# A change to a kernel

A Trainium2 kernel in raw Bass for eight cores. Each change is traced through the code before it is run; then its result is given, and at the end why.

## The inputs

From the reference program:

~~~python
kernel_name = 'mk_sandwich_d1_jaxref_1024_8283ee'
def setup_inputs(seed: int = 0):
    np.random.seed(seed)
    _w = jnp.asarray
    def _L0_attn_setup():
        import jax, jax.numpy as jnp
        import numpy as np
        D_MODEL = 1024
        N_HEADS = 16
        HEAD_DIM = 64
        WINDOW = 512
        ROPE_BASE = 10000.0
        def _rope_tables(L, hd, dtype):
            inv_freq = 1.0 / ROPE_BASE ** (jnp.arange(0, hd, 2, dtype=jnp.float32) / hd)
            freqs = jnp.arange(L, dtype=jnp.float32)[:, None] * inv_freq[None, :]
            cos = jnp.repeat(jnp.cos(freqs), 2, axis=-1).astype(dtype)
            sin = jnp.repeat(jnp.sin(freqs), 2, axis=-1).astype(dtype)
            return (cos, sin)
        def _rotate_half(x):
            x1 = x[..., ::2]
            x2 = x[..., 1::2]
            return jnp.stack((-x2, x1), axis=-1).reshape(x.shape)
        key = jax.random.key(seed)
        k1, k2, k3 = jax.random.split(key, 3)
        x = jax.random.normal(k1, (1, 4096, D_MODEL), jnp.float32)
        w_qkv = jax.random.normal(k2, (D_MODEL, 3 * D_MODEL), jnp.float32) * 0.02
        w_out = jax.random.normal(k3, (D_MODEL, D_MODEL), jnp.float32) * 0.02
        return {'x': x, 'w_qkv': w_qkv, 'w_out': w_out}
    _L0_attn_in = _L0_attn_setup()
    def _L0_ffn_setup():
        import jax, jax.numpy as jnp
        import numpy as np
        DIM = 1024
        def _reference_tuple_inner(x, W_r, W_k, W_v, mu_r, mu_k):
            B, T, C = x.shape
            x_prev = jnp.concatenate([jnp.zeros((B, 1, C), x.dtype), x[:, :-1, :]], axis=1)
            xr = mu_r * x + (1.0 - mu_r) * x_prev
            xk = mu_k * x + (1.0 - mu_k) * x_prev
            r = jax.nn.sigmoid(jnp.einsum('btc,dc->btd', xr, W_r))
            k = jnp.einsum('btc,dc->btd', xk, W_k)
            k_act = jnp.square(jax.nn.relu(k))
            out = r * jnp.einsum('btc,dc->btd', k_act, W_v)
            new_state = x[:, -1, :]
            return (out, new_state)
        key = jax.random.key(seed)
        ks = jax.random.split(key, 6)
        B, T, C = (8, 2048, DIM)
        x = jax.random.normal(ks[0], (B, T, C), dtype=jnp.float32)
        s = 1.0 / np.sqrt(C)
        W_r = jax.random.uniform(ks[1], (C, C), jnp.float32, -s, s)
        W_k = jax.random.uniform(ks[2], (C, C), jnp.float32, -s, s)
        W_v = jax.random.uniform(ks[3], (C, C), jnp.float32, -s, s)
        mu_r = jax.random.uniform(ks[4], (C,), jnp.float32)
        mu_k = jax.random.uniform(ks[5], (C,), jnp.float32)
        return {'x': x, 'W_r': W_r, 'W_k': W_k, 'W_v': W_v, 'mu_r': mu_r, 'mu_k': mu_k}
    _L0_ffn_in = _L0_ffn_setup()
    _d = {
        "L0_attn_x": _L0_attn_in["x"],
        "L0_attn_w_qkv": _L0_attn_in["w_qkv"],
        "L0_attn_w_out": _L0_attn_in["w_out"],
        "L0_ffn_W_r": _L0_ffn_in["W_r"],
        "L0_ffn_W_k": _L0_ffn_in["W_k"],
        "L0_ffn_W_v": _L0_ffn_in["W_v"],
        "L0_ffn_mu_r": _L0_ffn_in["mu_r"],
        "L0_ffn_mu_k": _L0_ffn_in["mu_k"],
    }
    _x0 = _d["L0_attn_x"]
    _d["L0_attn_x"] = jax.random.normal(jax.random.fold_in(jax.random.key(seed), 1), (4, 4096, 1024), dtype=_x0.dtype)
    del _x0
    return _d
~~~

## The kernel

This version passes the check below. Parts that the changes do not touch are left out, as marked.

~~~python
import numpy as np
import ml_dtypes
import concourse.bass as bass
import concourse.mybir as mybir
from concourse.bass_utils import run_bass_kernel_spmd
from contextlib import ExitStack
F32 = mybir.dt.float32
BF16 = mybir.dt.bfloat16
AF = mybir.ActivationFunctionType
ALU = mybir.AluOpType
AX = mybir.AxisListType
bfloat16 = ml_dtypes.bfloat16
D = 1024
NH = 16
HD = 64
EXT = 2560
NT = 20
QT0 = 3
NQ = NT - QT0
OUT_T = 2048
MASKV = -1e30
EPS = 1e-5
R = 8
RP = 6
SEMS = (
    "setup", "consts_on", "wk", "wv", "wq", "wo", "wff",
    "xA", "xB", "tabA", "tabB", "resA", "resB", "spA", "spB",
    "mv1", "rstd1", "xln", "mm", "emptyA", "emptyB", "nat",
    "sc", "mx", "nm", "rowE", "rowO", "st", "ex", "msk", "av", "oev",
    "mv2", "rstd2", "nb2", "t1n", "x2",
    "ld0", "ld1", "ld2", "ld3", "ld4", "ld5", "ld6", "ld7", "mv3", "rstd3", "xl2", "x2T", "mix", "mm2", "relu", "kact", "sg1", "sg2", "sig",
    "ff", "mv4", "rstd4", "nb4", "t2", "ob",
    "store0", "store1", "store2", "store3", "store4", "store5", "store6", "store7",
)
SLOT = {"x": 0, "k0": 1, "k1": 3, "q0": 5, "kt": 6, "q1": 7, "m": 28, "v0": 9, "qt": 10, "v1": 11,
        "ot": 54, "w0": 55, "w1": 57}
ALL_TILES = ("x", "k0", "k1", "kt", "v0", "v1")
S_OFF = 12
ST_OFF = 30
AV_LAG = 3
N_FIRST = -40
N_LAST = 20 * (NT - 1) + 64
def tile_at(n, off, first):
    t, rest = divmod(n - off, 20)
    return t if rest == 0 and first <= t < NT else None
def mm_units():
    order = []
    for n in range(N_FIRST, N_LAST):
        for kind, off in SLOT.items():
            t = tile_at(n, off, 0 if kind in ALL_TILES else QT0)
            if t is not None:
                order.append((kind, t))
    return {u: i for i, u in enumerate(order)}
MMI = mm_units()
def mm_no(kind, t):
    return MMI[(kind, t)] + 1
def pair_no(t, p):
    return (t - QT0) * 8 + p
def unit_at(n, lag):
    t, u = divmod(n - ST_OFF - lag, 20)
    g, kb = divmod(u, 5)
    if not QT0 <= t < NT or (t == QT0 and kb == 0):
        return None
    return t, g, kb
def unit_no(t, g, kb):
    if t == QT0:
        return g * 4 + kb - 1
    return 16 + (t - QT0 - 1) * 20 + g * 5 + kb
def mask_no(t, g, kb):
    if t == QT0:
        return g
    return 4 + (t - QT0 - 1) * 8 + g * 2 + (1 if kb == 4 else 0)
def group_no(t, g):
    return (t - QT0) * 4 + g
def rope_no(t, i):
    if t < QT0:
        return 2 * t + i
    return 6 + 4 * (t - QT0) + i
def build_nc():
    nc = bass.Bass("TRN2", target_bir_lowering=False)
    d_x = nc.dram_tensor("x_ext", [EXT, D], F32, kind="ExternalInput").ap()
    d_wqkv = nc.dram_tensor("wqkv", [D, 3 * D], F32, kind="ExternalInput").ap()
    d_wout = nc.dram_tensor("wout", [D, D], F32, kind="ExternalInput").ap()
    d_wr = nc.dram_tensor("wr", [D, D], F32, kind="ExternalInput").ap()
    d_wk = nc.dram_tensor("wk", [D, D], F32, kind="ExternalInput").ap()
    d_wv = nc.dram_tensor("wv", [D, D], F32, kind="ExternalInput").ap()
    d_tabs = nc.dram_tensor("tabs", [128, EXT], F32, kind="ExternalInput").ap()
    d_mus = nc.dram_tensor("mus", [128, 16], F32, kind="ExternalInput").ap()
    d_consts = nc.dram_tensor("consts", [128, 8], F32, kind="ExternalInput").ap()
    d_ident = nc.dram_tensor("ident", [128, 128], BF16, kind="ExternalInput").ap()
    d_mq = nc.dram_tensor("mq", [128, 5 * 640], BF16, kind="ExternalInput").ap()
    d_out = nc.dram_tensor("out", [OUT_T, D], F32, kind="ExternalOutput").ap()
    d_spill = nc.dram_tensor("x2spill", [NQ * 128, D], F32, kind="Internal").ap()
    es = ExitStack()
    S = {n: es.enter_context(nc.semaphore(n)) for n in SEMS}
    nums = sorted(h.num for h in S.values())
    rng = range(nums[0], nums[-1] + 1)
    assert len(nums) == len(rng)
    nc.all_engine_barrier()
    nc.gpsimd.dma_reset(rng)
    nc.gpsimd.sem_clear(rng)
    nc.all_engine_barrier()
    with es:
        consts = es.enter_context(nc.sbuf_tensor("sb_consts", [128, 8], F32))
        mus = es.enter_context(nc.sbuf_tensor("sb_mus", [128, 16], F32))
        ident = es.enter_context(nc.sbuf_tensor("sb_ident", [128, 128], BF16))
        wbig = es.enter_context(nc.sbuf_tensor("wbig", [128, 24 * 1024], BF16))
        CE = consts[:, 2:3]
        CH = consts[:, 3:4]
        CHALO = consts[:, 5:6]
        def wslice(base, c, lo, n):
            return wbig[:, base * 8192 + c * 1024 + lo:base * 8192 + c * 1024 + lo + n]
        with ExitStack() as p1:
            def sb(name, shape, dt):
                return p1.enter_context(nc.sbuf_tensor(name, shape, dt))
            wout_b = sb("wout_b", [128, 8 * 1024], BF16)
            kE = sb("kE", [128, 8192], BF16)
            kO = sb("kO", [128, 8192], BF16)
            v_aug = sb("v_aug", [128, R * 16 * 65], BF16)
            qE = sb("qE", [128, 2048], BF16)
            qO = sb("qO", [128, 2048], BF16)
            xb = sb("xb", [128, 2048], F32)
            tabs = sb("sb_tabs", [128, 256], F32)
            xln = sb("xln", [128, 2048], BF16)
# ... lines 125 to 135 left out
            junk = sb("junk", [128, 1280], BF16)
            nmf = sb("nmf", [128, 128], F32)
            nmb = sb("nmb", [128, 256], BF16)
            mT = sb("mT", [128, 128], BF16)
            rl = sb("rl", [128, 4], F32)
            st1 = sb("st1", [128, 32], F32)
            st2 = sb("st2", [128, 32], F32)
            PS = p1.enter_context(nc.psum_tensor("PS", [128, 4096], F32))
            PSf = PS.ap()
            PSb = PS.ap().bitcast(BF16)
            def mm_col(kind, t):
                return 3072 + (MMI[(kind, t)] % 2) * 512
            def empty_sem(kind, t):
                return S["emptyA"] if MMI[(kind, t)] % 2 == 0 else S["emptyB"]
            def empty_cnt(kind, t):
                return MMI[(kind, t)] // 2 + 1
            def wait_bank(pe, kind, t):
                i = MMI[(kind, t)]
                if i >= 2:
                    pe.wait_ge(S["emptyA"] if i % 2 == 0 else S["emptyB"], i // 2)
            def xsem(t):
                return S["xA"] if t % 2 == 0 else S["xB"]
            def tabsem(t):
                return S["tabA"] if t % 2 == 0 else S["tabB"]
            def ressem(t):
                return S["resA"] if t % 2 == 0 else S["resB"]
            def spsem(t):
                return S["spA"] if t % 2 == 0 else S["spB"]
            def odd_even_cnt(t, first):
                return 16 * ((t - first) // 2 + 1)
            def x_tile(t):
                return xb[:, (t % 2) * 1024:(t % 2) * 1024 + 1024]
            def x2_tile(t):
                return x2s[:, (t % 2) * 1024:(t % 2) * 1024 + 1024]
            def stat(tab, t, k, n):
                return tab[:, (t % 2) * 16 + k:(t % 2) * 16 + k + n]
            def s_pieces(t, odd):
                blocks = [kb for kb in range(5) if not (t == QT0 and kb == 0)]
                pieces = []
                for kb in blocks:
                    col = (896 if odd else 0) + kb * 128
                    slot = (t - 4 + kb) % R
                    if pieces:
                        kb0, col0, n0 = pieces[-1]
                        if col0 // 512 == col // 512 and (t - 4 + kb0) % R + n0 == slot:
                            pieces[-1] = (kb0, col0, n0 + 1)
                            continue
                    pieces.append((kb, col, 1))
                return pieces
            def sync_p1(sync):
                for dst, src in ((consts, d_consts), (mus, d_mus), (ident, d_ident), (mqs, d_mq)):
                    sync.dma_start(out=dst[:], in_=src).then_inc(S["setup"], 16)
                for n in range(N_FIRST, N_LAST):
# ... lines 189 to 194 left out
                    if t is not None:
                        if t >= 2:
                            done = "k1" if t - 2 < QT0 else "q1"
                            sync.wait_ge(empty_sem(done, t - 2), empty_cnt(done, t - 2))
                        sync.dma_start(out=tabs[:, (t % 2) * 128:(t % 2) * 128 + 128],
# ... lines 200 to 206 left out
                    if t is not None:
                        par = (t % 2) * 1024
                        sync.wait_ge(empty_sem("m", t), empty_cnt("m", t))
                        sync.dma_start(out=bass.AP(qE, 64 * 2048 + par, [[2048, 1], [128, 8], [1, 128]]),
                                       in_=mT[64:72, :]).then_inc(S["rowE"], 16)
                        sync.dma_start(out=bass.AP(qO, par, [[2048, 1], [128, 8], [1, 128]]),
                                       in_=mT[0:8, :]).then_inc(S["rowO"], 16)
                    t = tile_at(n, 63, QT0)
                    if t is not None:
                        sync.wait_ge(S["x2"], t - QT0 + 1)
                        sync.dma_start(out=d_spill[(t - 3) * 128:(t - 2) * 128, :], in_=x2_tile(t)).then_inc(spsem(t), 16)
            def transposes(pe, kind, t, src, base):
                col = 2 * mm_col(kind, t)
                for c in range(8):
                    last = pe.transpose(PSb[:, col + c * 128:col + (c + 1) * 128],
                                        src[:, base + c * 128:base + (c + 1) * 128], ident[:])
                last.then_inc(S["mm"], 1)
            def product(pe, kind, t, lhs, lbase, base, lo):
                col = mm_col(kind, t)
                for c in range(8):
                    last = pe.matmul(PSf[:, col:col + 512], lhs[:, lbase + c * 128:lbase + (c + 1) * 128],
                                     wslice(base, c, lo, 512), start=(c == 0), stop=(c == 7))
                last.then_inc(S["mm"], 1)
            def tensor_p1(pe):
                pe.wait_ge(S["setup"], 64)
                pe.wait_ge(S["consts_on"], 2)
                for n in range(N_FIRST, N_LAST):
                    unit = unit_at(n, 0)
                    if unit is not None:
                        t, g, kb = unit
                        no = unit_no(t, g, kb)
                        if g == 0 and kb == (1 if t == QT0 else 0):
                            pe.wait_ge(S["rowE"], 16 * (t - QT0 + 1))
                            pe.wait_ge(S["rowO"], 16 * (t - QT0 + 1))
                        if no >= 2:
                            pe.wait_ge(S["ex"], no - 1)
                        for i in range(4):
                            kk, qq = (kO, qO) if i % 2 else (kE, qE)
                            p = 2 * g + i // 2
                            kc = p * 1024 + ((t - 4 + kb) % R) * 128
                            qc = (t % 2) * 1024 + p * 128
                            last = pe.matmul(PSf[:, 1536 + (no % 2) * 512 + i * 128:1536 + (no % 2) * 512 + (i + 1) * 128],
                                             kk[:, kc:kc + 128], qq[:, qc:qc + 128], start=True, stop=True)
                        last.then_inc(S["st"], 1)
                    t = tile_at(n, SLOT["x"], 0)
                    if t is not None:
                        wait_bank(pe, "x", t)
                        pe.wait_ge(S["xln"], t + 1)
                        transposes(pe, "x", t, xln, (t % 2) * 1024)
                    t = tile_at(n, SLOT["k0"], 0)
                    if t is not None:
                        if t == 0:
                            pe.wait_ge(S["wk"], 64)
                        wait_bank(pe, "k0", t)
                        pe.wait_ge(empty_sem("x", t), empty_cnt("x", t))
                        product(pe, "k0", t, xlt, (t % 2) * 1024, 1, 0)
                    t = tile_at(n, SLOT["k1"], 0)
                    if t is not None:
                        wait_bank(pe, "k1", t)
                        product(pe, "k1", t, xlt, (t % 2) * 1024, 1, 512)
                    t = tile_at(n, SLOT["q0"], QT0)
                    if t is not None:
                        if t == QT0:
                            pe.wait_ge(S["wq"], 64)
                        wait_bank(pe, "q0", t)
                        product(pe, "q0", t, xlt, (t % 2) * 1024, 0, 0)
                    t = tile_at(n, SLOT["kt"], 0)
                    if t is not None:
                        wait_bank(pe, "kt", t)
                        pe.wait_ge(S["nat"], rope_no(t, 1) + 1)
                        transposes(pe, "kt", t, knat, 0)
                    t = tile_at(n, SLOT["q1"], QT0)
                    if t is not None:
                        wait_bank(pe, "q1", t)
                        product(pe, "q1", t, xlt, (t % 2) * 1024, 0, 512)
                    t = tile_at(n, SLOT["m"], QT0)
                    if t is not None:
                        wait_bank(pe, "m", t)
                        pe.wait_ge(S["nm"], t - QT0 + 1)
                        col = 2 * mm_col("m", t)
                        pe.transpose(PSb[:, col:col + 128], nmb[:, (t % 2) * 128:(t % 2) * 128 + 128],
                                     ident[:]).then_inc(S["mm"], 1)
                    t = tile_at(n, SLOT["v0"], 0)
                    if t is not None:
                        if t == 0:
                            pe.wait_ge(S["wv"], 64)
                        wait_bank(pe, "v0", t)
                        product(pe, "v0", t, xlt, (t % 2) * 1024, 2, 0)
                    t = tile_at(n, SLOT["qt"], QT0)
                    if t is not None:
                        wait_bank(pe, "qt", t)
                        pe.wait_ge(S["nat"], rope_no(t, 3) + 1)
                        transposes(pe, "qt", t, qnat, 0)
                    t = tile_at(n, SLOT["v1"], 0)
                    if t is not None:
                        wait_bank(pe, "v1", t)
                        product(pe, "v1", t, xlt, (t % 2) * 1024, 2, 512)
                    t = tile_at(n, SLOT["ot"], QT0)
                    if t is not None:
                        wait_bank(pe, "ot", t)
                        pe.wait_ge(S["oev"], group_no(t, 3) + 1)
                        transposes(pe, "ot", t, onat, 0)
                    for h, kind in enumerate(("w0", "w1")):
                        t = tile_at(n, SLOT[kind], QT0)
                        if t is not None:
                            if t == QT0:
                                pe.wait_ge(S["wo"], 64)
                            wait_bank(pe, kind, t)
                            pe.wait_ge(empty_sem("ot", t), empty_cnt("ot", t))
                            col = mm_col(kind, t)
                            for c in range(8):
                                last = pe.matmul(PSf[:, col:col + 512], oTs[:, c * 128:(c + 1) * 128],
                                                 wout_b[:, c * 1024 + h * 512:c * 1024 + h * 512 + 512],
                                                 start=(c == 0), stop=(c == 7))
                            last.then_inc(S["mm"], 1)
                    for p in range(8):
                        t = tile_at(n, S_OFF + 2 * p, QT0)
                        if t is not None:
                            if p == 0:
                                pe.wait_ge(empty_sem("kt", t), empty_cnt("kt", t))
                                pe.wait_ge(empty_sem("qt", t), empty_cnt("qt", t))
                            if pair_no(t, p) > 0:
                                pe.wait_ge(S["mx"], pair_no(t, p))
                            qc = (t % 2) * 1024 + p * 128
                            for odd in range(2):
                                kk, qq = (kO, qO) if odd else (kE, qE)
                                for kb, col, nb in s_pieces(t, odd):
                                    kc = p * 1024 + ((t - 4 + kb) % R) * 128
                                    last = pe.matmul(PSf[:, col:col + nb * 128], qq[:, qc:qc + 128],
                                                     kk[:, kc:kc + nb * 128], start=True, stop=True)
                            last.then_inc(S["sc"], 1)
                    unit = unit_at(n, AV_LAG)
                    if unit is not None:
                        t, g, kb = unit
                        no = unit_no(t, g, kb)
                        first = kb == (1 if t == QT0 else 0)
                        if kb == 4 or (kb == 0 and t > QT0):
                            pe.wait_ge(S["msk"], mask_no(t, g, kb) + 1)
                        else:
                            pe.wait_ge(S["ex"], no + 1)
                        if first:
                            if g == 0:
                                pe.wait_ge(empty_sem("v1", t), empty_cnt("v1", t))
                            if group_no(t, g) > 0:
                                pe.wait_ge(S["oev"], group_no(t, g))
                        for i in range(4):
                            vc = ((t - 4 + kb) % R) * 1040 + (4 * g + i) * 65
                            last = pe.matmul(PSf[:, 2560 + i * 65:2560 + (i + 1) * 65],
                                             Pb[:, (no % RP) * 512 + i * 128:(no % RP) * 512 + (i + 1) * 128],
                                             v_aug[:, vc:vc + 65],
                                             start=(first and i == 0), stop=(kb == 4 and i == 3))
                        last.then_inc(S["av"], 1)
            def rope(ve, kind, t, i):
                no = rope_no(t, i)
                base = mm_col(kind, t)
                toff = (no % 2) * 512
                tb = (t % 2) * 128
                if no >= 2:
                    ve.wait_ge(S["nat"], no - 1)
                ve.wait_ge(S["mm"], mm_no(kind, t))
                ve.tensor_tensor(bass.AP(tmpA, toff, [[1024, 128], [64, 8], [32, 2], [1, 32]]),
                                 bass.AP(PS, base, [[4096, 128], [64, 8], [32, 2], [1, 32]]),
                                 bass.AP(tabs, tb, [[256, 128], [0, 8], [0, 2], [1, 32]]), ALU.mult)
                ve.tensor_tensor(bass.AP(tmpB, toff, [[1024, 128], [64, 8], [32, 2], [1, 32]]),
                                 bass.AP(PS, base + 32, [[4096, 128], [64, 8], [-32, 2], [1, 32]]),
                                 bass.AP(tabs, tb + 64, [[256, 128], [0, 8], [32, 2], [1, 32]]),
                                 ALU.mult).then_inc(empty_sem(kind, t), 1)
            def vector_p1(ve):
                ve.memset(kE[64:128, :], 0.0)
                ve.memset(kO[0:64, :], 0.0)
                ve.memset(qE[64:128, :], 0.0)
                ve.memset(qO[0:64, :], 0.0)
                ve.memset(nmf[:], 0.0)
                ve.memset(nmb[:], 0.0)
                ve.drain()
                ve.memset(kE[64:65, :], 1.0)
                ve.memset(kO[0:1, :], 1.0).then_inc(S["consts_on"], 1)
                ve.memset(bass.AP(v_aug, 64, [[R * 1040, 128], [65, R * 16], [1, 1]]), 1.0).then_inc(S["consts_on"], 1)
                ve.wait_ge(S["setup"], 64)
                for n in range(N_FIRST, N_LAST):
                    for i, kind in ((0, "k0"), (1, "k1"), (2, "q0"), (3, "q1")):
                        t = tile_at(n, SLOT[kind], 0 if i < 2 else QT0)
                        if t is not None:
                            if i == 0:
                                ve.wait_ge(tabsem(t), odd_even_cnt(t, 0))
                            rope(ve, kind, t, i)
                    t = tile_at(n, SLOT["m"], QT0)
                    if t is not None:
                        col = 2 * mm_col("m", t)
                        ve.wait_ge(S["mm"], mm_no("m", t))
                        if t > QT0:
                            ve.wait_ge(S["rowE"], 16 * (t - QT0))
                            ve.wait_ge(S["rowO"], 16 * (t - QT0))
                        ve.tensor_copy(mT[:], PSb[:, col:col + 128]).then_inc(empty_sem("m", t), 1)
                    for p in range(8):
                        t = tile_at(n, S_OFF + 2 * p, QT0)
                        if t is not None:
                            lo = 128 if t == QT0 else 0
                            mcol = (t - 4 if 4 <= t <= 7 else 4) * 640
                            ve.wait_ge(S["sc"], pair_no(t, p) + 1)
                            if pair_no(t, p) > 0:
                                ve.wait_ge(S["mx"], pair_no(t, p))
                            ve.tensor_tensor_reduce(out=junk[:, lo:640], in0=PSf[:, lo:640],
                                                    in1=mqs[:, mcol + lo:mcol + 640], scale=-1.0, scalar=3e38,
                                                    op0=ALU.add, op1=ALU.min, accum_out=nmf[:, 64 + p:65 + p])
                            ve.tensor_tensor_reduce(out=junk[:, 640 + lo:1280], in0=PSf[:, 896 + lo:1536],
                                                    in1=mqs[:, mcol + lo:mcol + 640], scale=-1.0, scalar=3e38,
                                                    op0=ALU.add, op1=ALU.min, accum_out=nmf[:, p:p + 1]).then_inc(S["mx"], 1)
                            if p == 7:
                                par = (t % 2) * 128
                                ve.wait_ge(S["mx"], pair_no(t, p) + 1)
                                ve.tensor_tensor(nmb[:, par:par + 128], nmf[:], nmb[:, par:par + 128],
                                                 ALU.add).then_inc(S["nm"], 1)
                    unit = unit_at(n, AV_LAG)
                    if unit is not None and unit[2] == 4:
                        t, g, kb = unit
                        ve.wait_ge(S["av"], unit_no(t, g, 4) + 1)
                        ve.reciprocal(rl[:], bass.AP(PS, 2560 + 64, [[4096, 128], [65, 4]]))
                        ve.drain()
                        if g == 0 and t > QT0:
                            ve.wait_ge(S["mm"], mm_no("ot", t - 1))
                        ve.tensor_tensor(bass.AP(onat, g * 256, [[1024, 128], [64, 4], [1, 64]]),
                                         bass.AP(PS, 2560, [[4096, 128], [65, 4], [1, 64]]),
                                         bass.AP(rl, 0, [[4, 128], [1, 4], [0, 64]]), ALU.mult).then_inc(S["oev"], 1)
                    t = tile_at(n, -9, 0)
                    if t is not None:
                        ve.wait_ge(xsem(t), odd_even_cnt(t, 0))
                        ve.bn_stats(stat(st1, t, 0, 6), x_tile(t)[:, 0:512])
                        ve.bn_stats(stat(st1, t, 6, 6), x_tile(t)[:, 512:1024])
                        ve.drain()
                        ve.bn_aggr(stat(st1, t, 12, 2), stat(st1, t, 0, 12)).then_inc(S["mv1"], 1)
                    t = tile_at(n, -5, 0)
                    if t is not None:
                        ve.wait_ge(S["rstd1"], t + 1)
                        if t >= 2:
                            ve.wait_ge(S["mm"], mm_no("x", t - 2))
                        ve.tensor_scalar(xln[:, (t % 2) * 1024:(t % 2) * 1024 + 1024], x_tile(t), stat(st1, t, 12, 1),
                                         stat(st1, t, 14, 1), ALU.subtract, ALU.mult).then_inc(S["xln"], 1)
                    t = tile_at(n, 56, QT0)
                    if t is not None:
                        ve.wait_ge(empty_sem("w0", t), empty_cnt("w0", t))
                        ve.bn_stats(stat(st2, t, 0, 6), t1[:, 0:512])
                    t = tile_at(n, 58, QT0)
                    if t is not None:
                        ve.wait_ge(empty_sem("w1", t), empty_cnt("w1", t))
                        ve.bn_stats(stat(st2, t, 6, 6), t1[:, 512:1024])
                        ve.drain()
                        ve.bn_aggr(stat(st2, t, 12, 2), stat(st2, t, 0, 12)).then_inc(S["mv2"], 1)
                    t = tile_at(n, 60, QT0)
                    if t is not None:
                        ve.wait_ge(S["rstd2"], t - QT0 + 1)
                        ve.scalar_tensor_tensor(stat(st2, t, 15, 1), stat(st2, t, 12, 1), -1.0, stat(st2, t, 14, 1),
                                                ALU.mult, ALU.mult).then_inc(S["nb2"], 1)
            def rstd_of(sc, tab, t, done):
                sc.activation(stat(tab, t, 14, 1), stat(tab, t, 13, 1), AF.Ln, bias=CE, scale=1.0)
                sc.drain()
                sc.activation(stat(tab, t, 14, 1), stat(tab, t, 14, 1), AF.Exp, bias=0.0, scale=CH).then_inc(S[done], 1)
            def scalar_p1(sc):
                sc.wait_ge(S["setup"], 64)
                for n in range(N_FIRST, N_LAST):
                    unit = unit_at(n, 0)
                    if unit is not None:
                        t, g, kb = unit
                        no = unit_no(t, g, kb)
                        sc.wait_ge(S["st"], no + 1)
                        if no >= RP:
                            sc.wait_ge(S["av"], no - RP + 1)
                        halo = 4 <= t <= 7 and t - 4 + kb < 4
                        sc.activation(Pb[:, (no % RP) * 512:(no % RP) * 512 + 512],
                                      PSf[:, 1536 + (no % 2) * 512:2048 + (no % 2) * 512], AF.Exp,
                                      bias=CHALO if halo else 0.0, scale=0.125).then_inc(S["ex"], 1)
                    t = tile_at(n, SLOT["x"], 0)
                    if t is not None:
                        col = 2 * mm_col("x", t)
                        sc.wait_ge(S["mm"], mm_no("x", t))
                        sc.activation(xlt[:, (t % 2) * 1024:(t % 2) * 1024 + 1024], PSb[:, col:col + 1024],
                                      AF.Copy).then_inc(empty_sem("x", t), 1)
                    t = tile_at(n, SLOT["kt"], 0)
                    if t is not None:
                        col = 2 * mm_col("kt", t)
                        sc.wait_ge(S["consts_on"], 2)
                        sc.wait_ge(S["mm"], mm_no("kt", t))
                        sc.activation(bass.AP(kE, (t % R) * 128, [[8192, 64], [1024, 8], [1, 128]]),
                                      PSb[0:64, col:col + 1024].rearrange("p (c f) -> p c f", c=8), AF.Copy)
                        sc.activation(bass.AP(kO, 64 * 8192 + (t % R) * 128, [[8192, 64], [1024, 8], [1, 128]]),
                                      PSb[64:128, col:col + 1024].rearrange("p (c f) -> p c f", c=8),
                                      AF.Copy).then_inc(empty_sem("kt", t), 1)
                    for h, kind in enumerate(("v0", "v1")):
                        t = tile_at(n, SLOT[kind], 0)
                        if t is not None:
                            col = mm_col(kind, t)
                            sc.wait_ge(S["mm"], mm_no(kind, t))
                            sc.activation(bass.AP(v_aug, (t % R) * 1040 + h * 520, [[R * 1040, 128], [65, 8], [1, 64]]),
                                          PSf[:, col:col + 512].rearrange("p (h d) -> p h d", h=8),
                                          AF.Copy).then_inc(empty_sem(kind, t), 1)
                    t = tile_at(n, SLOT["qt"], QT0)
                    if t is not None:
                        col = 2 * mm_col("qt", t)
                        par = (t % 2) * 1024
                        sc.wait_ge(S["mm"], mm_no("qt", t))
                        sc.activation(qE[0:64, par:par + 1024], PSb[0:64, col:col + 1024], AF.Copy)
                        sc.activation(qO[64:128, par:par + 1024], PSb[64:128, col:col + 1024],
                                      AF.Copy).then_inc(empty_sem("qt", t), 1)
                    t = tile_at(n, SLOT["ot"], QT0)
                    if t is not None:
                        col = 2 * mm_col("ot", t)
                        sc.wait_ge(S["mm"], mm_no("ot", t))
                        sc.activation(oTs[:], PSb[:, col:col + 1024], AF.Copy).then_inc(empty_sem("ot", t), 1)
                    for h, kind in enumerate(("w0", "w1")):
                        t = tile_at(n, SLOT[kind], QT0)
                        if t is not None:
                            col = mm_col(kind, t)
                            sc.wait_ge(S["mm"], mm_no(kind, t))
                            if t > QT0 and h == 0:
                                sc.wait_ge(S["x2"], t - QT0)
                            sc.activation(t1[:, h * 512:h * 512 + 512], PSf[:, col:col + 512],
                                          AF.Copy).then_inc(empty_sem(kind, t), 1)
                    t = tile_at(n, -8, 0)
# ... lines 525 to 536 left out
            def weight_load(gp, dst, src, sem):
                for c in range(4):
                    gp.dma_start(out=dst[:, 2 * c:2 * c + 2, :], in_=src[:, 2 * c:2 * c + 2, :]).then_inc(S[sem], 16)
            def gpsimd_p1(gp):
# ... lines 541 to 547 left out
                for n in range(N_FIRST, N_LAST):
                    unit = unit_at(n, 0)
                    if unit is not None:
# ... lines 551 to 554 left out
                        if kb == 0:
                            gp.wait_ge(S["ex"], no + 1)
                            gp.affine_select(out=pv, in_=pv, pattern=[[0, 4], [-1, 128]], compare_op=ALU.is_gt,
                                             fill=0.0, base=0, channel_multiplier=1).then_inc(S["msk"], 1)
                        if kb == 4:
                            gp.wait_ge(S["ex"], no + 1)
                            gp.affine_select(out=pv, in_=pv, pattern=[[0, 4], [1, 128]], compare_op=ALU.is_ge,
                                             fill=0.0, base=0, channel_multiplier=-1).then_inc(S["msk"], 1)
                    for i, kind in ((0, "k0"), (1, "k1"), (2, "q0"), (3, "q1")):
                        t = tile_at(n, SLOT[kind], 0 if i < 2 else QT0)
                        if t is not None:
                            no = rope_no(t, i)
                            toff = (no % 2) * 512
                            dst = knat if i < 2 else qnat
                            gp.wait_ge(empty_sem(kind, t), empty_cnt(kind, t))
                            if i == 0 and t > 0:
# ... lines 571 to 573 left out
                            gp.tensor_tensor(dst[:, (i % 2) * 512:(i % 2) * 512 + 512], tmpA[:, toff:toff + 512],
                                             tmpB[:, toff:toff + 512], ALU.add).then_inc(S["nat"], 1)
                    t = tile_at(n, 62, QT0)
                    if t is not None:
                        gp.wait_ge(S["t1n"], t - QT0 + 1)
                        gp.wait_ge(ressem(t), odd_even_cnt(t, QT0))
                        gp.tensor_tensor(x2_tile(t), x2_tile(t), t1[:], ALU.add).then_inc(S["x2"], 1)
                    t = tile_at(n, SLOT["v1"], 0)
                    if t == NT - 1:
# ... lines 583 to 591 left out
        with ExitStack() as p2:
            def sb(name, shape, dt):
                return p2.enter_context(nc.sbuf_tensor(name, shape, dt))
# ... lines 595 to 605 left out
            PS2 = p2.enter_context(nc.psum_tensor("PS2", [128, 4096], F32))
            PF = PS2.ap()
            PB2 = PS2.ap().bitcast(BF16)
            def ld_tile(i):
                return x2t[:, (i % 8) * 1024:(i % 8) * 1024 + 1024]
            def ld_sem(i):
                return S["ld%d" % (i % 8)]
            def store_sem(g):
                return S["store%d" % (g % 8)]
            def sp2sem(i):
                return S["spA"] if (i + 3) % 2 == 0 else S["spB"]
            def stat2(tab, i, k, n):
                return tab[:, (i % 2) * 16 + k:(i % 2) * 16 + k + n]
            def unit2(s, kind, i):
                return s * 24 + {"k": i, "r": 8 + i, "v": 16 + i}[kind]
            UNITS = ([("k", i) for i in range(8)] +
                     [("r", 0), ("r", 1), ("r", 2), ("r", 3), ("v", 0), ("v", 1), ("r", 4), ("r", 5),
                      ("v", 2), ("v", 3), ("r", 6), ("r", 7), ("v", 4), ("v", 5), ("v", 6), ("v", 7)])
            POS = {u: i for i, u in enumerate(UNITS)}
            def pos2(s, kind, i):
                return s * 24 + POS[(kind, i)]
            def bank2(s, kind, i):
                return (pos2(s, kind, i) % 6) * 512
            def owner(pos):
                s, i = divmod(pos, 24)
                kind, j = UNITS[i]
                return s, kind, j
            def sync_p2(sync):
                for i in range(17):
                    if i >= 8:
                        if i == 8:
                            sync.wait_ge(S["xl2"], 1)
                        else:
                            sync.wait_ge(store_sem(i - 9), 16 * ((i - 9) // 8 + 1))
                    sync.wait_ge(sp2sem(i), 16 * (i // 2 + 1))
# ... lines 641 to 651 left out
            def turn_x2(pe, i):
                pe.wait_ge(S["xl2"], i + 1)
                if i >= 2:
                    pe.wait_ge(S["x2T"], i - 1)
                col = 2 * (3072 + (i % 2) * 512)
                for c in range(8):
                    last = pe.transpose(PB2[:, col + c * 128:col + (c + 1) * 128],
                                        xl2[:, (i % 2) * 1024 + c * 128:(i % 2) * 1024 + (c + 1) * 128], ident[:])
                last.then_inc(S["mm"], 1)
            def free_bank2(pe, pos):
                if pos >= 6:
                    s, kind, j = owner(pos - 6)
                    if kind == "k":
                        pe.wait_ge(S["kact"], s * 8 + j + 1)
                    if kind == "r":
                        pe.wait_ge(S["sg1"], s * 8 + j + 1)
                    if kind == "v":
                        pe.wait_ge(S["ff"], s * 8 + j + 1)
            def tensor_p2(pe):
# ... lines 671 to 674 left out
                for s in range(4):
                    xo = (s % 2) * 4096
                    for i, (kind, j) in enumerate(UNITS):
# ... lines 678 to 680 left out
                        if kind == "k":
                            if j == 0:
                                pe.wait_ge(S["mix"], s + 1)
                            for c in range(8):
                                last = pe.matmul(PF[:, col:col + 512], wslice(0, c, j * 128, 128),
                                                 xkT[:, xo + c * 512:xo + c * 512 + 512], start=(c == 0), stop=(c == 7))
                        if kind == "r":
                            o, h = divmod(j, 2)
                            for c in range(8):
                                last = pe.matmul(PF[:, col:col + 512],
                                                 xrT[:, xo + c * 512 + o * 128:xo + c * 512 + o * 128 + 128],
                                                 wslice(1, c, h * 512, 512), start=(c == 0), stop=(c == 7))
                        if kind == "v":
# ... lines 694 to 696 left out
                            for c in range(8):
                                last = pe.matmul(PF[:, col:col + 512],
                                                 kaT[:, c * 512 + o * 128:c * 512 + o * 128 + 128],
                                                 wslice(2, c, h * 512, 512), start=(c == 0), stop=(c == 7))
                        last.then_inc(S["mm2"], 1)
                        if s < 3 and i in (2, 4, 6, 8):
                            turn_x2(pe, 5 + 4 * s + (i - 2) // 2)
            def ln3(ve, i):
                ve.wait_ge(ld_sem(i), 16 * (i // 8 + 1))
                ve.bn_stats(stat2(st3, i, 0, 6), ld_tile(i)[:, 0:512])
                ve.bn_stats(stat2(st3, i, 6, 6), ld_tile(i)[:, 512:1024])
                ve.drain()
                ve.bn_aggr(stat2(st3, i, 12, 2), stat2(st3, i, 0, 12)).then_inc(S["mv3"], 1)
            def norm3(ve, i):
                ve.wait_ge(S["rstd3"], i + 1)
                if i >= 2:
                    ve.wait_ge(S["mm"], mm_no("w1", NT - 1) + i - 1)
                ve.tensor_scalar(xl2[:, (i % 2) * 1024:(i % 2) * 1024 + 1024], ld_tile(i), stat2(st3, i, 12, 1),
                                 stat2(st3, i, 14, 1), ALU.subtract, ALU.mult).then_inc(S["xl2"], 1)
            def carry(ve, s):
                cur = (s % 2) * 4160
                prv = ((s - 1) % 2) * 4160
                ve.wait_ge(S["x2T"], 1 + 4 * s)
                ve.tensor_copy(bass.AP(x2T, cur + 7, [[8320, 128], [520, 8], [1, 1]]),
                               bass.AP(x2T, prv + 519, [[8320, 128], [520, 8], [1, 1]]))
            def mix_diff(ve, s):
                cur = (s % 2) * 4160
                ve.wait_ge(S["x2T"], 5 + 4 * s)
                ve.drain()
                ve.tensor_tensor(bass.AP(dbuf, 0, [[4096, 128], [512, 8], [1, 512]]),
                                 bass.AP(x2T, cur + 8, [[8320, 128], [520, 8], [1, 512]]),
                                 bass.AP(x2T, cur + 7, [[8320, 128], [520, 8], [1, 512]]), ALU.subtract)
                ve.drain()
            def mix_chunk(ve, s, c):
                cur = (s % 2) * 4160
                xo = (s % 2) * 4096
                xp = bass.AP(x2T, cur + c * 520 + 7, [[8320, 128], [1, 512]])
                if s >= 2 and c == 0:
                    ve.wait_ge(S["mm2"], pos2(s - 2, "r", 7) + 1)
                ve.scalar_tensor_tensor(xrT[:, xo + c * 512:xo + c * 512 + 512], dbuf[:, c * 512:(c + 1) * 512],
                                        mus[:, c:c + 1], xp, ALU.mult, ALU.add)
                last = ve.scalar_tensor_tensor(xkT[:, xo + c * 512:xo + c * 512 + 512], dbuf[:, c * 512:(c + 1) * 512],
                                               mus[:, 8 + c:9 + c], xp, ALU.mult, ALU.add)
                if c == 7:
                    last.then_inc(S["mix"], 1)
            def ff_out(ve, s, j):
                g, h = divmod(s * 8 + j, 2)
# ... lines 744 to 756 left out
            def nb4(ve, g):
                ve.wait_ge(S["rstd4"], g + 1)
                ve.scalar_tensor_tensor(stat2(st4, g, 15, 1), stat2(st4, g, 12, 1), -1.0, stat2(st4, g, 14, 1),
                                        ALU.mult, ALU.mult).then_inc(S["nb4"], 1)
# ... lines 761 to 787 left out
            def rstd2(sc, tab, i, done):
                sc.activation(stat2(tab, i, 14, 1), stat2(tab, i, 13, 1), AF.Ln, bias=CE, scale=1.0)
                sc.drain()
                sc.activation(stat2(tab, i, 14, 1), stat2(tab, i, 14, 1), AF.Exp, bias=0.0, scale=CH).then_inc(S[done], 1)
            def x2T_out(sc, i):
# ... lines 793 to 795 left out
                if i == 0:
                    sc.activation(bass.AP(x2T, 7, [[8320, 128], [520, 8], [1, 1]]), src[:, :, 127:128],
                                  AF.Copy).then_inc(S["x2T"], 1)
                else:
                    s, o = divmod(i - 1, 4)
                    if s >= 2:
# ... lines 802 to 804 left out
            def kact_out(sc, s, j):
                col = bank2(s, "k", j)
                sc.wait_ge(S["mm2"], pos2(s, "k", j) + 1)
                sc.activation(PF[:, col:col + 512], PF[:, col:col + 512], AF.Relu).then_inc(S["relu"], 1)
                sc.wait_ge(S["relu"], s * 8 + j + 1)
                if s > 0 and j == 0:
                    sc.wait_ge(S["mm2"], pos2(s - 1, "v", 7) + 1)
                sc.activation(kaT[:, j * 512:(j + 1) * 512], PF[:, col:col + 512], AF.Square).then_inc(S["kact"], 1)
            def sig_out(sc, s, j):
                no = s * 8 + j
                col = bank2(s, "r", j)
                r = rb[:, (no % 4) * 512:(no % 4) * 512 + 512]
                sc.wait_ge(S["mm2"], pos2(s, "r", j) + 1)
                if no >= 4:
                    sc.wait_ge(S["ff"], no - 3)
                sc.activation(r, PF[:, col:col + 512], AF.Exp, bias=0.0, scale=-1.0).then_inc(S["sg1"], 1)
                sc.wait_ge(S["sg1"], no + 1)
                sc.activation(r, r, AF.Ln, bias=1.0, scale=1.0).then_inc(S["sg2"], 1)
                sc.wait_ge(S["sg2"], no + 1)
                sc.activation(r, r, AF.Exp, bias=0.0, scale=-1.0).then_inc(S["sig"], 1)
            def t2_out(sc, g):
                fo = (g % 2) * 1024
                sc.wait_ge(S["mv4"], g + 1)
                rstd2(sc, st4, g, "rstd4")
                sc.wait_ge(S["nb4"], g + 1)
                sc.activation(ffb[:, fo:fo + 1024], ffb[:, fo:fo + 1024], AF.Identity, bias=stat2(st4, g, 15, 1),
                              scale=stat2(st4, g, 14, 1)).then_inc(S["t2"], 1)
# ... lines 832 to 855 left out
            def gpsimd_p2(gp):
                for g in range(16):
                    fo = (g % 2) * 1024
                    gp.wait_ge(S["t2"], g + 1)
                    gp.tensor_tensor(ld_tile(g + 1), ld_tile(g + 1), ffb[:, fo:fo + 1024], ALU.add).then_inc(S["ob"], 1)
            with nc.Block() as block:
                block.sync(sync_p2)
# ... lines 863 to 892 left out
def _consts_for(half):
    consts = np.zeros((128, 8), np.float32)
    consts[:, 2] = EPS
    consts[:, 3] = -0.5
    consts[:, 5] = 0.0 if half else MASKV
    return consts
def _tabs_for(pos):
    p = np.maximum(pos, 0).astype(np.float64)
    inv_freq = 1.0 / 10000.0 ** (np.arange(0, HD, 2, dtype=np.float64) / HD)
    fr = p[:, None] * inv_freq[None, :]
    cos = np.cos(fr)
    sin = np.sin(fr)
    t = np.zeros((EXT, 128), np.float32)
    t[:, 0:32] = cos
    t[:, 32:64] = cos
    t[:, 64:96] = -sin
    t[:, 96:128] = sin
    return t
def _tabs_sbufmajor(t):
    out = np.zeros((128, EXT), np.float32)
    for j in range(NT):
        out[:, j * 128:(j + 1) * 128] = t[j * 128:(j + 1) * 128, :]
    return out
def _mq_for(half):
    ii = np.arange(128)
    first = np.where(ii[None, :] >= ii[:, None] + 1, 0.0, MASKV).astype(np.float32)
    diag = np.where(ii[None, :] <= ii[:, None], 0.0, MASKV).astype(np.float32)
    out = np.zeros((128, 5, 640), np.float32)
    out[:, :, 0:128] = first[:, None, :]
    out[:, :, 512:640] = diag[:, None, :]
    if half == 0:
        for q in range(4):
            out[:, q, 0:(4 - q) * 128] = MASKV
    return out.reshape(128, 5 * 640).astype(bfloat16)
def kernel(L0_attn_x, L0_attn_w_qkv, L0_attn_w_out, L0_ffn_W_r, L0_ffn_W_k,
# ... lines 928 to 939 left out
    for core in range(8):
        b, half = core // 2, core % 2
        if half == 0:
            x_ext = np.concatenate([np.zeros((512, D), np.float32), x[b, 0:2048]], axis=0)
        else:
            x_ext = np.ascontiguousarray(x[b, 1536:4096])
        in_maps.append({
            "x_ext": x_ext,
            "wqkv": sh["wqkv"], "wout": sh["wout"],
            "wr": sh["wr"], "wk": sh["wk"], "wv": sh["wv"],
            "tabs": (tabs_o if half else tabs_e),
            "mus": sh["mus"], "consts": _consts_for(half),
            "ident": sh["ident"],
            "mq": (mq_o if half else mq_e),
        })
    nc = build_nc()
    res = run_bass_kernel_spmd(nc, in_maps, core_ids=list(range(8)))
    out = np.zeros((4, 4096, D), np.float32)
    for core in range(8):
# ... lines 959 to 962 left out
~~~

## The check

Each version is built for the chip and then run in the instruction-level simulator with its race detector on. The run must end, and the outputs must be finite and agree with the reference within bounds. A version can fail by a data race, a semaphore race, a deadlock, NaN or inf, wrong values, a read of memory that it has not written, or a refusal by the build. The simulator fills memory that was never written with NaN and refuses most reads of bytes that still belong to an earlier tile.

## Change 1, to the kernel above

~~~diff
--- before.py
+++ after.py
@@ -328,12 +328,16 @@
                             if pair_no(t, p) > 0:
                                 pe.wait_ge(S["mx"], pair_no(t, p))
                             qc = (t % 2) * 1024 + p * 128
-                            for odd in range(2):
-                                kk, qq = (kO, qO) if odd else (kE, qE)
-                                for kb, col, nb in s_pieces(t, odd):
-                                    kc = p * 1024 + ((t - 4 + kb) % R) * 128
-                                    last = pe.matmul(PSf[:, col:col + nb * 128], qq[:, qc:qc + 128],
-                                                     kk[:, kc:kc + nb * 128], start=True, stop=True)
+                            even, odd = s_pieces(t, 0), s_pieces(t, 1)
+                            even = even[-1:] + even[:-1]
+                            odd = odd[1:] + odd[:1] if t > QT0 else odd
+                            for i in range(max(len(even), len(odd))):
+                                for hi, pieces, kk, qq in ((0, even, kE, qE), (64, odd, kO, qO)):
+                                    if i < len(pieces):
+                                        kb, col, nb = pieces[i]
+                                        kc = p * 1024 + ((t - 4 + kb) % R) * 128
+                                        last = pe.matmul(PSf[:, col:col + nb * 128], qq[hi:hi + 64, qc:qc + 128],
+                                                         kk[hi:hi + 64, kc:kc + nb * 128], start=True, stop=True)
                             last.then_inc(S["sc"], 1)
                     unit = unit_at(n, AV_LAG)
                     if unit is not None:
@@ -415,8 +419,7 @@
                             if p == 7:
                                 par = (t % 2) * 128
                                 ve.wait_ge(S["mx"], pair_no(t, p) + 1)
-                                ve.tensor_tensor(nmb[:, par:par + 128], nmf[:], nmb[:, par:par + 128],
-                                                 ALU.add).then_inc(S["nm"], 1)
+                                ve.tensor_copy(nmb[:, par:par + 128], nmf[:]).then_inc(S["nm"], 1)
                     unit = unit_at(n, AV_LAG)
                     if unit is not None and unit[2] == 4:
                         t, g, kb = unit
~~~

### Trace

1. The diff, in order.
 - Hunk 1, PE score products: the contraction falls from 128 partitions to 64 (`hi:hi + 64`, with hi 0 for kE/qE and 64 for kO/qO). Pieces are reordered and interleaved, and `last` may now be an even or an odd piece. It touches PS columns 0-639 and 896-1535 (banks 0, 1, 2), kE, kO, qE, qO and `sc`.
 - Hunk 2, Vector: `nmb = nmf + nmb` becomes `nmb = nmf`, rounded to bf16. It touches nmf, nmb and `nm`.

2. Which terms leave the contraction? kE holds data in rows 0-63 (the `kt` activation), 1.0 in row 64 and zeros in 65-127. qE has data in 0-63, and row 64 receives `mT[64:72]` by DMA. kO has data in 64-127, 1.0 in row 0 and zeros in 1-63; qO row 0 receives `mT[0:8]`. The old sum for an even head was q.k + 1.0*qE[64], and row 64 of that parity held tile t-2's value, since tile t's DMA comes after slot 28 and the scores run at 12 to 26. The new slices keep exactly rows 0-63 for even heads and 64-127 for odd heads. The stale row and the zeros drop out, and no data row is lost.

3. Does hunk 2 match? The old reduction gave min(-(S + m_old + mask)) = -max(S + mask) - m_old, and adding nmb of the same parity (m_old) gave -max(S + mask). The new score has no m_old, so nmf is already -max(S + mask). For t=3 and 4, m_old was 0 and both forms agree. For t=5 the old form needed the addition; the new form has nothing to cancel. Had only one hunk been made the values would be off; together they agree.
 Columns: even accumulates to `64 + p`, odd to `p`. After the `m` transpose these are mT rows 64-71 and 0-7, which the DMAs take for qE row 64 and qO row 0. The other nmf columns are 0.0 from the memset, so all 128 columns copied are written.

4. Does the exponent path still get its row? The `st` products still use full `kk[:, ...]` and `qq[:, ...]`, so row 64 and row 0 enter there after the `rowE` and `rowO` waits. The memsets of zeros and ones remain and serve it.

5. Pieces, by hand. For t=3, blocks are kb 1-4 in slots 0-3. even = (1,128,3), (4,512,1), rotated to (4), (1). odd = (1,1024,4), all in bank 2, not rotated. Order: E4 bank 1, O1-4 bank 2, E1-3 bank 0. Columns 128-639 and 1024-1535 are filled. Vector reads from lo=128 and 896+128=1024, so exactly the written columns.
 For t=4, slots are 0-4. even = (0,0,4), (4,512,1). odd = (0,896,1), (1,1024,4). Order: E4 bank 1 (128 columns), O1-4 bank 2 (512), E0-3 bank 0 (512), O0 bank 1 (128).
 For t=8, slots are 4,5,6,7,0. odd = (0,896,1), (1,1024,3), (4,1408,1), rotated to 1-3, 4, 0. Order: E4, O1-3, E0-3, O4, O0.
 For t=9, slots are 5,6,7,0,1. Order: E4, O1-2, E0-2, O3-4, E3, O0.
 For t=10, slots are 6,7,0,1,2. Order: E4, O1, E0-1, O2-4, E2-3, O0.
 For t=11, slots are 7,0,1,2,3. even = (0), (1-3), (4) and odd = (0), (1-4). Order: E4, O1-4, E0, O0, E1-3.
 For t=19, slots are again 7,0,1,2,3, like t=11. Every piece is issued once, and no kc run crosses the ring end: at t=11, E1-3 reads slots 0-2 and O1-4 reads slots 0-3.

6. Is `even[-1:]` always the bank 1 piece? Column 512 starts a new bank against kb 3 at 384, so kb 4 is always its own piece. Is `odd[0]` always kb 0 alone when t > 3? 896//512 = 1 and 1024//512 = 2, so yes. The rotations move what they intend.

7. Row tiles in one bank. The contraction now sits on row groups 0-63 for even and 64-127 for odd, so neighbouring matmuls can run together. The Trainium skill's PSUM page says two TensorE writes from different row tiles into one bank and quadrant collide when simultaneous. Bank 0 has only even pieces and bank 2 only odd ones. Bank 1 has E4 (512-639) and O0 (896-1023). Can these overlap?
 E4 is always first. Before O0 comes at least one odd piece, on O0's own row group, and one even piece, on E4's own row group. The skill's TensorE page states that MATMULs start and end in program order. E0-3 uses E4's row group and has to follow its 128 columns through that group. O0 follows all of bank 2's 512 columns in its group: one piece of 512 at t=4 and t=11, 384+128 at t=8, 256+256 at t=9, 128+384 at t=10. E4 streams only 128. Drain differences are about the array depth, 128 cycles, so E4 is finished by then (128 + 128 is under 512). There is no overlap in time, though no semaphore separates them; the same in-order queue does.

8. Bank 1 across pairs: can pair p's O0 meet pair p+1's E4? Between them is `pe.wait_ge(S["mx"], pair_no(t, p))`, which needs Vector's second reduction of the earlier pair, itself after `sc`. Closed, also from t to t+1, because pair_no runs on.

9. Neighbours on PE: `st` writes banks 3 and 4, AV writes bank 5 (2560-2819), and projections write banks 6 and 7. Those full-height products share no bank with a score piece.

10. Flags. Each piece has start=True and stop=True, and nothing later accumulates. O0's start clears written bits over bank 1 but leaves E4's data, by the PSUM page. Vector reads data only, so E4's values survive.

11. The increment: `last.then_inc(S["sc"], 1)` sits on the last issued matmul. At t=11 that is E1-3 and elsewhere (t>3) it is O0. Could an earlier matmul of the other row group still run? The TensorE page says ends are in program order and one increment on the last tile is sound. The count stays one per pair, so `sc` >= pair_no+1 still holds.

12. Operand legality. Stationary `qq[hi:hi+64, 128]` and moving `kk[hi:hi+64, up to 512]` start on the same partition, 0 or 64. Both are bf16. The output has 128 partitions from 0, at most 512 fp32 columns, inside one bank. Start partitions 0 and 64 are allowed by the tiling rule.

13. Readiness of operands. kE/kO and qE/qO data for tile t are covered by `empty_sem("kt")` and `empty_sem("qt")` waits at p == 0; E4 first reads the newest slot after that wait. The row DMAs for tile t-1 touch other columns and only row 64 of qE or row 0 of qO, which the new slices do not read. The removed reads took no waits with them.

14. Vector's new copy. `ve.wait_ge(S["mx"], pair_no(t, p) + 1)` covers the read of nmf after both accumulators. nmb at parity t%2 was last read by the PE transpose `m` of t-2, whose `mm` count Vector waited for at n=20(t-2)+28, before 20t+26. The next write of nmf, at t+1 p=0, comes after a wait on `sc`, whose increment PE issues after its own `nm` wait for tile t; the access to nmf is the same span as the add had. fp32 SBUF to bf16 SBUF is an ordinary cast copy. `nm` still increments once.

15. Numbers. The maximum is now rounded once from the raw value. The rounded row only shifts the exponent, and numerator and denominator share it, so softmax stays exact up to bf16 noise. Each row has an unmasked diagonal key, so the value is finite.

16. Lines left out of sync_p1, scalar_p1 and gpsimd_p1 handle table loads, norms and Pb masks by their surroundings; none is needed for the steps above.

17. Forecast. The algebra of the two hunks agrees, and coverage and counts hold. The riskiest new access is O0 into bank 1 beside E4 from the other row tile. It is closed by `even = even[-1:] + even[:-1]` with `odd = odd[1:] + odd[:1]`, which puts a bank 2's worth of columns between them. What remains is a checker that demands more than in-order completion between row tiles. A pass is expected.

Verdict before the run: it passes the check (chance of passing: 83 in 100).

### Result

The version failed with a data race.

~~~text
PsumBankConflict: PSUM bank conflict (core 0): PE WRITE(PS) and the earlier PE WRITE(PS) both use PSUM bank 1, partitions 0-31, and nothing orders them: the earlier instruction is PE instruction #322 and engine PE is only synchronized with PE instructions through #305. PSUM collision: two Tensor Engine matmuls from different row tiles (stationary operands at SBUF partitions 0 and 64, tiling mode 64x128) write the same PSUM bank quadrant (partitions 0-127 and 0-127) without ordering. The PE array runs different row tiles of one tiling mode concurrently; on trn2 this is NRT error 1004 (PSUM_COLLISION) at 4 or more fp32 columns per matmul and silently wrong sums at 1-2 columns.
Prior Instruction I-662 :  PE Matmult out=[dt.float32@PS_set+512:[[4096, 128], [1, 128]]] in=[dt.bfloat16@kE_set+512:[[8192, 64], [1, 128]], dt.bfloat16@qE_set:[[2048, 64], [1, 128]]] start_tensor_calc=True stop_tensor_calc=True tile_size=(64, 128) tile_position=(0, 0) 
Current Instruction I-665 :  PE Matmult out=[dt.float32@PS_set+896:[[4096, 128], [1, 128]]] in=[dt.bfloat16@kO_set+524288:[[8192, 64], [1, 128]], dt.bfloat16@qO_set+131072:[[2048, 64], [1, 128]]] start_tensor_calc=True stop_tensor_calc=True tile_size=(64, 128) tile_position=(64, 0)  update:S[sc]++1
~~~

## Trying a fix

The message names two PE writes of PSUM bank 1: I-662 (PE instruction #322), kE at partition 0 into column 512, then I-665, kO at partition 64 into column 896. `kE_set+512` is slot 4, so this is t=4, p=0: E4, O1-4, E0-3, O0. The slices `hi:hi + 64` put E4 and O0 on different row tiles; before, every piece used all 128 rows. Step 7 met this pair but took queue order and column counts for ordering. PE is synchronized only through #305; the `mx` wait precedes both pieces. At t=3 no odd piece uses bank 1. O0 must wait for E4's completion. Moving O0 is no cure: each parity needs 640 columns, and banks 3 to 7 are taken. A semaphore between the two keeps the 64-row products.

~~~diff
--- before.py
+++ after.py
@@ -27,5 +27,5 @@
     "xA", "xB", "tabA", "tabB", "resA", "resB", "spA", "spB",
     "mv1", "rstd1", "xln", "mm", "emptyA", "emptyB", "nat",
-    "sc", "mx", "nm", "rowE", "rowO", "st", "ex", "msk", "av", "oev",
+    "sc", "mx", "nm", "rowE", "rowO", "st", "ex", "msk", "av", "oev", "bank1",
     "mv2", "rstd2", "nb2", "t1n", "x2",
     "ld0", "ld1", "ld2", "ld3", "ld4", "ld5", "ld6", "ld7", "mv3", "rstd3", "xl2", "x2T", "mix", "mm2", "relu", "kact", "sg1", "sg2", "sig",
@@ -336,7 +336,11 @@
                                     if i < len(pieces):
                                         kb, col, nb = pieces[i]
+                                        if hi == 64 and kb == 0:
+                                            pe.wait_ge(S["bank1"], pair_no(t, p) + 1)
                                         kc = p * 1024 + ((t - 4 + kb) % R) * 128
                                         last = pe.matmul(PSf[:, col:col + nb * 128], qq[hi:hi + 64, qc:qc + 128],
                                                          kk[hi:hi + 64, kc:kc + nb * 128], start=True, stop=True)
+                                        if hi == 0 and kb == 4:
+                                            last.then_inc(S["bank1"], 1)
                             last.then_inc(S["sc"], 1)
                     unit = unit_at(n, AV_LAG)
~~~

E4 is always the first piece and its own, so `bank1` gains one per pair, also at t=3, and O0 waits for `pair_no(t, p) + 1`, already issued: no deadlock. E4 is never `last`, so `sc` keeps its count. The next pair's E4 stays behind `mx`; banks 0 and 2 each have one row tile. Remaining risks are the added semaphore, which must keep the numbers contiguous, and a hidden fault in later tiles or the new copy. Chance of passing: 88 in 100.

The patched version passed the check.

The pass confirms that the bank conflict is gone and that no second fault showed in this check; the patched version was not run on a chip. It is a cure: `bank1` rises on E4's completion and O0 waits for it. What it gives up is any overlap of E4 with O0 and the PE work queued behind O0. The 64-row slices stay. The new `nmb` copy was not tested alone.

## Why change 1 failed

The rule that decides is the message's own: different row tiles of one tiling mode writing one bank quadrant need ordering. The Trainium skill's PSUM page agrees and leaves that synchronization to software. Before the change these columns were written with 128-row operands, so no separate row tiles met there.

A real overlap raises error 1004 at these 128 columns. Whether the chip reaches it is unclear (not run).

The trace in hindsight. Step 7 found the exact pair, the bank and the rule, then ended with "There is no overlap in time, though no semaphore separates them; the same in-order queue does." That put a timing estimate (128 + 128 under 512) and in-order ends in place of the synchronization that the cited rule asks for. The same TensorE page says that matmuls of different row groups run concurrently with starts about 4 ns apart, so queue order alone is not one write finishing before the other starts. The printed PE block waits only before the pieces of a pair (on `mx`, and at p == 0 on the `kt` and `qt` counts), which was enough to forecast the race.

Step 17 repeated the error by saying that the two rotation lines close the access. Step 11 has a slip that does not bear on the fault: by step 5, t=19 has the order of t=11, so its last piece is also E1-3, not O0. Step 8 holds: `mx` orders one pair's O0 before the next pair's E4. The piece orders in step 5 recount correctly, and the single `sc` increment of step 11 stays in the patched version.

To carry over. When matmuls of one tiling mode read from different row tiles (partitions 0-63 and 64-127 here), list the PSUM banks that each row tile writes, and for every shared bank and quadrant look for a wait or an explicit drain that puts the later matmul after the earlier one's completion, a wait either directly as `bank1` does or through another engine as `mx` does. Issue order and intervening columns are not that wait.
